# A change to a kernel

A Trainium2 kernel in raw Bass. Each change is traced through the code before it is run; then its result is given, and at the end why.

## The inputs

The reference program's inputs, by name, type and shape:

~~~text
dense_ctx: float32 [512, 16]
ids: int32 [512, 50]
tbl_0: float32 [1250, 16]
tbl_1: float32 [125000, 16]
tbl_2: float32 [12500, 16]
tbl_3: float32 [12500, 16]
tbl_4: float32 [12500, 16]
tbl_5: float32 [125000, 16]
tbl_6: float32 [125000, 16]
tbl_7: float32 [12500, 16]
tbl_8: float32 [1000, 16]
tbl_9: float32 [1250, 16]
tbl_10: float32 [1250, 16]
tbl_11: float32 [125000, 16]
tbl_12: float32 [1250, 16]
tbl_13: float32 [1000, 16]
tbl_14: float32 [1000, 16]
tbl_15: float32 [12500, 16]
tbl_16: float32 [125000, 16]
tbl_17: float32 [1250, 16]
tbl_18: float32 [12500, 16]
tbl_19: float32 [125000, 16]
tbl_20: float32 [1000, 16]
tbl_21: float32 [125000, 16]
tbl_22: float32 [1250, 16]
tbl_23: float32 [1250, 16]
tbl_24: float32 [125000, 16]
tbl_25: float32 [1250, 16]
tbl_26: float32 [12500, 16]
tbl_27: float32 [125000, 16]
tbl_28: float32 [125000, 16]
tbl_29: float32 [1250, 16]
tbl_30: float32 [125000, 16]
tbl_31: float32 [12500, 16]
tbl_32: float32 [125000, 16]
tbl_33: float32 [125000, 16]
tbl_34: float32 [1250, 16]
tbl_35: float32 [125000, 16]
tbl_36: float32 [1000, 16]
tbl_37: float32 [1000, 16]
tbl_38: float32 [12500, 16]
tbl_39: float32 [12500, 16]
tbl_40: float32 [12500, 16]
tbl_41: float32 [12500, 16]
tbl_42: float32 [1000, 16]
tbl_43: float32 [1250, 16]
tbl_44: float32 [1000, 16]
tbl_45: float32 [1250, 16]
tbl_46: float32 [1000, 16]
tbl_47: float32 [1250, 16]
tbl_48: float32 [1000, 16]
tbl_49: float32 [12500, 16]
W_top1: float32 [1241, 512]
b_top1: float32 [512]
W_top2: float32 [512, 256]
b_top2: float32 [256]
W_top3: float32 [256, 1]
~~~

## The kernel

This version passes the check below.

~~~python
import numpy as np
import concourse.bass as bass
from concourse import mybir
from contextlib import ExitStack
P = 128
FIELDS, DIM, BATCH = 50, 16, 512
GROUPS = P // DIM
LOCALS = BATCH // GROUPS
STEP = 4
STEPS = LOCALS // STEP
PER_STEP = STEP * GROUPS
GATHERED = 27
PICKED = FIELDS - GATHERED
LOW = 8
SHORT, LONG = 1000, 1250
SHORTS = 10
LONGS = PICKED - SHORTS
TABS = PICKED + LONGS
QUAD = 32
ON_ACT = [g for g in range(PICKED) if g%3==2]
ON_DVE = [g for g in range(PICKED) if g not in ON_ACT]
PER = 6
BATCHES = [range(g, min(g + PER, PICKED)) for g in range(0, PICKED, PER)]
LAST_ROWS = STEP * GATHERED
BLOCKS = -(-(STEPS - 1) * LAST_ROWS // P) + 1
BLOCK_OF = [-(-(k + 1) * LAST_ROWS // P) - 1 for k in range(STEPS - 1)] + [BLOCKS - 1]
EARLY = [*range(1, 9), 12]
H1, H2 = 512, 256
MS = H1 // P
K1 = 13
SETS = {"A": (0, 13), "B": (13, 26), "C": (26, 39), "D": (39, 50)}
LEFT = list(range(0, 50)) + list(range(0, 13))
RIGHT = list(range(13, 50)) + list(range(26, 50))
RCOL = 64
BANDS = {"A": (0, LEFT[0:39]), "D": (39, LEFT[39:63]),
         "B": (RCOL, RIGHT[0:37]), "C": (RCOL + 37, RIGHT[37:61])}
NL, NR = len(LEFT), len(RIGHT)
COLS = 13
WL, WR = 24, 26
SPARE = 125
CHUNKS = [range(0, 2), range(2, 6), range(6, 10), range(10, 14), range(14, 15), range(15, 16)]
GROUPED = [[0], [1], [2], [3], [4, 5]]
SPLIT = [2, 3]
PIECES = [slice(0, 5), slice(5, 9), slice(9, K1)]
def lower(k):
    return 6 if k in EARLY else 5
TAB_PARTS = [slice(0, 9), slice(9, PICKED), slice(PICKED, TABS)]
def field_order(sizes):
    order = sorted(range(len(sizes)), key=lambda f: (-sizes[f], f))
    return order[:GATHERED] + sorted(order[GATHERED:], key=lambda f: (sizes[f], f))
def w1_rows(order):
    pair, n = {}, 0
    for i in range(FIELDS):
        for j in range(i + 1, FIELDS):
            pair[(i, j)] = n
            n += 1
    rows = np.full((P, K1), -1, np.int64)
    for name, (lo, hi) in SETS.items():
        first, members = BANDS[name]
        for c in range(hi - lo):
            for r, m in enumerate(members):
                a, b = order[m], order[lo + c]
                key = (min(a, b), max(a, b))
                if key in pair:
                    rows[first + r, c] = pair.pop(key)
    assert not pair
    for k in range(DIM + 1):
        rows[SPARE + k % 3, k // 3] = n + k
    return rows
C_ID, C_FOLD, C_MASK, C_Q, C_QB, C_H, C_ALL = 0, 128, 192, 200, 202, 204, 205
def constants():
    c = np.zeros((P, C_ALL), np.float32)
    p = np.arange(P)
    c[:, C_ID:C_ID + P] = np.eye(P)
    for odd in range(2):
        c[p, C_FOLD + QUAD * odd + DIM * odd + p % DIM] = 1
    c[p, C_MASK + p // DIM] = 1
    c[:, C_Q], c[:, C_Q + 1] = p, -p
    c[:, C_QB], c[:, C_QB + 1] = P + p % QUAD, -(P + p % QUAD)
    c[:, C_H] = p // DIM
    return c
def build(nc, table, idx, offs, picked_ids, tabs_in, const_in, rest_in, zrow_in, corner_in, w1_in, w2_in, b2_in,
          w3_in, scratch, out):
    fp32, f32r = mybir.dt.float32, mybir.dt.float32r
    i32, u8 = mybir.dt.int32, mybir.dt.uint8
    ALU, ACT, AX = mybir.AluOpType, mybir.ActivationFunctionType, mybir.AxisListType
    with ExitStack() as ctx:
        def sb(name, shape, dt=fp32):
            return ctx.enter_context(nc.sbuf_tensor(name, shape, dt))
        def ps(name, shape):
            return ctx.enter_context(nc.psum_tensor(name, shape, fp32))
        def sem(name):
            return ctx.enter_context(nc.semaphore(name))
        ids = sb("ids", [P, BLOCKS * GROUPS], i32)
        off = sb("off", [P, BLOCKS * GROUPS], i32)
        rows = sb("rows", [P, BLOCKS * GROUPS], i32)
        emb = sb("emb", [P, BLOCKS, GROUPS * DIM])
        const = sb("const", [P, C_ALL])
        NF = PICKED * BATCH // P
        pid = sb("pid", [P, NF], i32)
        qh32 = sb("qh32", [P, 2, NF], i32)
        qh8 = sb("qh8", [P, 2, NF], u8)
        QB = -(-LONGS // 4)
        qb = sb("qb", [P, QB, BATCH], u8)
        w1 = sb("w1", [P, K1, H1])
        z = sb("z", [P, K1, BATCH])
        qh = z[:, :, :].rearrange("p k b -> p (k b)").bitcast(u8)[:, 0:2 * PICKED * BATCH]
        qh = qh.rearrange("p (a f b) -> p a f b", a=2, b=BATCH)
        flat = sb("flat", [P, (BLOCKS - 1) * P])
        xt = sb("xt", [P, STEPS, STEP, P])
        NBD = 2
        bd = sb("bd", [P, NBD, GROUPS, STEP, FIELDS])
        w2 = sb("w2", [P, MS, H2])
        b2 = sb("b2", [P, H2])
        w3 = sb("w3", [P, H2])
        h1 = sb("h1", [P, H1])
        h1s = sb("h1s", [P, MS, 64])
        h1t = sb("h1t", [P, 2, MS, P])
        h2 = sb("h2", [P, H2])
        h2w = sb("h2w", [P, H2])
        y = sb("y", [P, len(GROUPED)])
        tabs = w1[:, :, :].rearrange("p k n -> p (k n)")[:, 0:TABS * P].rearrange("p (g x) -> p g x", x=P)
        NOH, NMK = 4, 2 * PER
        with ExitStack() as picking:
            def early(name, shape, dt=fp32):
                return picking.enter_context(nc.sbuf_tensor(name, shape, dt))
            hi = early("hi", [P, TABS, P], f32r)
            lo = early("lo", [P, TABS, P], f32r)
            onehot = early("onehot", [P, NOH, BATCH], f32r)
            onehot_b = early("onehot_b", [P, 2, BATCH], f32r)
            apart = early("apart", [P, 2, BATCH])
            masked = early("masked", [P, NMK, BATCH])
        w1_hi = sb("w1_hi", [P, K1, H1], f32r)
        w1_lo = sb("w1_lo", [P, K1, H1], f32r)
        z_hi = sb("z_hi", [P, K1, P], f32r)
        z_lo = sb("z_lo", [P, K1, P], f32r)
        tr = ps("tr", [P, P])
        gram = ps("gram", [P, 2, STEP, 256])
        h1p = ps("h1p", [P, H1])
        h1tp = ps("h1tp", [P, MS, P])
        h2p = ps("h2p", [P, 512])
        pick = gram[:, :, :, :].rearrange("p a b n -> p (a b n)").rearrange("p (s n) -> p s n", n=BATCH)
        h1_of = [h1p] * (len(CHUNKS) - 1) + [gram[:, STEPS % 2, 0:2, :].rearrange("p b n -> p (b n)")]
        sums = [h1p[:, :], h1tp[:, :, :].rearrange("p m b -> p (m b)"), h2p[:, :], h1p[:, :]]
        ids_here, rows_ready = sem("ids_here"), sem("rows_ready")
        const_here, pid_here = sem("const_here"), sem("pid_here")
        tabs_here = [sem(f"tabs_here{i}") for i in range(3)]
        split, qh_ready, scratch_ready = sem("split"), sem("qh_ready"), sem("scratch_ready")
        qh_here = [sem(f"qh_here{i}") for i in range(len(BATCHES))]
        qb_here = sem("qb_here")
        hi_ready, lo_ready = sem("hi_ready"), sem("lo_ready")
        onehot_act, onehot_dve, onehot_b_ready = sem("onehot_act"), sem("onehot_dve"), sem("onehot_b_ready")
        apart_ready = sem("apart_ready")
        picked, masked_ready = sem("picked"), sem("masked_ready")
        summed, small_ready = sem("summed"), sem("small_ready")
        rest_here, w2_here = sem("rest_here"), sem("w2_here")
        w1_here = [sem(f"w1_here{i}") for i in range(len(PIECES))]
        w1_hi_ready, w1_lo_ready = sem("w1_hi_ready"), sem("w1_lo_ready")
        z_hi_ready, z_lo_ready = sem("z_hi_ready"), sem("z_lo_ready")
        gathered = [sem(f"gathered{j}") for j in range(BLOCKS)]
        turned, flat_ready, xt_ready = sem("turned"), sem("flat_ready"), sem("xt_ready")
        bd_low, bd_high, h1_added = sem("bd_low"), sem("bd_high"), sem("h1_added")
        gram_ready, z_d, z_c, z_a, z_b = [sem(n) for n in ("gram_ready", "z_d", "z_c", "z_a", "z_b")]
        h1_ready, h1_copied, h1_turned, h1t_ready = sem("h1_ready"), sem("h1_copied"), sem("h1_turned"), sem("h1t_ready")
        h2_ready, h2_biased, y_ready, stored = sem("h2_ready"), sem("h2_biased"), sem("y_ready"), sem("stored")
        block = ctx.enter_context(nc.Block())
        def samples(*chunks):
            return sum(len(CHUNKS[c]) for c in chunks) * PER_STEP
        def gram_at(first, n, k, width, at, cols):
            v = gram[first:first + n, k % 2, :, 0:GROUPS * width]
            return v.rearrange("p b (o j) -> p b o j", j=width)[:, :, :, at:at + cols]
        def z_at(first, n, k, cols):
            v = z[first:first + n, 0:cols, k * PER_STEP:(k + 1) * PER_STEP]
            return v.rearrange("p c (b o) -> p b o c", o=GROUPS)
        @block.gpsimd
        def _(pool):
            pool.wait_ge(rows_ready, 1)
            for k in range(BLOCKS):
                for o in range(GROUPS):
                    n = k * GROUPS + o
                    pool.indirect_dma_start(
                        out=emb[:, k, o * DIM:(o + 1) * DIM], out_offset=None, in_=table[:, :],
                        in_offset=bass.IndirectOffsetOnAxis(ap=rows[:, n:n + 1], axis=0)).then_inc(gathered[k], 16)
        @block.sync
        def _(sp):
            sp.dma_start(ids[:, :], idx).then_inc(ids_here, 16)
            sp.dma_start(off[:, :], offs).then_inc(ids_here, 16)
            sp.wait_ge(qh_ready, 1)
            sp.dma_start(scratch.rearrange("a (p x) -> p a x", p=P), qh8[:, :, :]).then_inc(scratch_ready, 16)
            sp.wait_ge(scratch_ready, 16)
            fields = scratch.rearrange("a (f b) -> a f b", b=BATCH)
            for i, f in enumerate(BATCHES):
                f = slice(f[0], f[-1] + 1)
                sp.dma_start(qh[:, :, f, :], fields[:, f, :].partition_broadcast(P)).then_inc(qh_here[i], 16)
                if i < 2:
                    sp.dma_start(tabs[:, TAB_PARTS[i + 1], :], tabs_in[:, TAB_PARTS[i + 1], :]).then_inc(tabs_here[i + 1], 16)
                if i == 0:
                    for j in range(P // QUAD):
                        own = fields[0, SHORTS + j:PICKED:4, :]
                        sp.dma_start(qb[QUAD * j:QUAD * (j + 1), 0:own.shape[0], :],
                                     own.partition_broadcast(QUAD)).then_inc(qb_here, 16)
            sp.wait_ge(lo_ready, 3)
            for i, part in enumerate(PIECES):
                sp.dma_start(w1[:, part, :], w1_in[:, part, :]).then_inc(w1_here[i], 16)
            sp.dma_start(w2[:, :, :], w2_in).then_inc(w2_here, 16)
            sp.dma_start(b2[:, :], b2_in.partition_broadcast(P)).then_inc(w2_here, 16)
            sp.dma_start(w3[:, :], w3_in.partition_broadcast(P)).then_inc(w2_here, 16)
            sp.wait_ge(masked_ready, PICKED)
            sp.dma_start(z[SPARE:P, :, :], rest_in).then_inc(rest_here, 16)
            sp.dma_start(z[NL:NL + 1, :, :], zrow_in).then_inc(rest_here, 16)
            sp.dma_start(z[39:NL, 11:13, :], corner_in).then_inc(rest_here, 16)
            for i, chunks in enumerate(GROUPED):
                sp.wait_ge(y_ready, i + 1)
                at, n = CHUNKS[chunks[0]][0] * PER_STEP, samples(*chunks)
                sp.dma_start(out[at:at + n, :], y[0:n, i:i + 1]).then_inc(stored, 16)
            sp.wait_ge(stored, 16 * len(GROUPED))
        @block.tensor
        def _(pe):
            def pick_rows(g):
                if g in ON_ACT:
                    pe.wait_ge(onehot_act, ON_ACT.index(g) + 1)
                else:
                    pe.wait_ge(onehot_dve, ON_DVE.index(g) + 1)
                pe.wait_ge(lo_ready, 1 if g < 9 else 2 if g < SHORTS else 3)
                if g >= 4:
                    pe.wait_ge(masked_ready, g - 3)
                terms = [(hi, g, onehot[:, g % NOH, :]), (lo, g, onehot[:, g % NOH, :])]
                if g >= SHORTS:
                    b = g - SHORTS
                    pe.wait_ge(onehot_b_ready, b // 4 + 1)
                    terms += [(hi, PICKED + b, onehot_b[:, b // 4 % 2, :]), (lo, PICKED + b, onehot_b[:, b // 4 % 2, :])]
                for i, (part, at, moving) in enumerate(terms):
                    mm = nc.tensor.matmul(pick[:, g % 4, :], part[:, at, :], moving,
                                          start=i == 0, stop=i == len(terms) - 1)
                mm.then_inc(picked, 1)
            def add_up(t):
                n = len(BATCHES[t])
                pe.wait_ge(masked_ready, BATCHES[t][-1] + 1)
                if t == 3:
                    pe.wait_ge(small_ready, 1)
                first = t % 2 * PER
                for odd in range(2):
                    for j in range(GROUPS // 2):
                        o = 2 * j + odd
                        mm = nc.tensor.matmul(
                            sums[t][QUAD * j:QUAD * (j + 1), 0:n * LOCALS],
                            const[:, C_FOLD + QUAD * odd:C_FOLD + QUAD * (odd + 1)],
                            masked[:, first:first + n, o * LOCALS:(o + 1) * LOCALS], start=odd == 0, stop=odd == 1)
                mm.then_inc(summed, 1)
            def turn_step(k):
                j = BLOCK_OF[k]
                if k and j == BLOCK_OF[k - 1]:
                    return
                pe.wait_ge(gathered[j], 16 * GROUPS)
                if j:
                    pe.wait_ge(flat_ready, j)
                nc.tensor.transpose(tr[:, :], emb[:, j, :], const[:, C_ID:C_ID + P]).then_inc(turned, 1)
            def top1(c, start=0, stop=K1):
                n = samples(c)
                at = CHUNKS[c][0] * PER_STEP
                ways = P // n
                if start == 0:
                    pe.wait_ge(z_a, CHUNKS[c][-1] + 1)
                    pe.wait_ge(z_b, CHUNKS[c][-1] + 1)
                    if 0 < c < len(CHUNKS) - 1:
                        pe.wait_ge(h1_copied, c)
                if c == 0 and start == 0:
                    pe.wait_ge(rest_here, 48)
                    for i in range(len(PIECES)):
                        pe.wait_ge(w1_here[i], 16)
                for k in range(start, stop):
                    w = k % ways
                    if c not in SPLIT:
                        mm = nc.tensor.matmul(h1_of[c][n * w:n * (w + 1), :], z[:, k, at:at + n], w1[:, k, :],
                                              start=k < ways, stop=k + ways >= K1)
                        continue
                    for i, part in enumerate(PIECES):
                        if k == part.start:
                            pe.wait_ge(z_lo_ready, len(PIECES) * SPLIT.index(c) + i + 1)
                            if c == SPLIT[0]:
                                pe.wait_ge(w1_lo_ready, part.stop)
                    nc.tensor.matmul(h1p[:, :], z_lo[:, k, :], w1_hi[:, k, :], start=k == 0, stop=False)
                    nc.tensor.matmul(h1p[:, :], z_hi[:, k, :], w1_lo[:, k, :], start=False, stop=False)
                    mm = nc.tensor.matmul(h1p[:, :], z_hi[:, k, :], w1_hi[:, k, :], start=False, stop=k == K1 - 1)
                if stop == K1:
                    mm.then_inc(h1_ready, 1)
            def turn(c):
                pe.wait_ge(h1_copied, c + 1)
                if c:
                    pe.wait_ge(h1t_ready, c)
                for m in range(MS):
                    mm = nc.tensor.transpose(h1tp[:, m, :], h1[:, m * P:(m + 1) * P], const[:, C_ID:C_ID + P])
                mm.then_inc(h1_turned, 1)
            def top2(i, start=0, stop=MS):
                n = samples(*GROUPED[i])
                if start == 0:
                    if i == 0:
                        pe.wait_ge(w2_here, 48)
                    else:
                        pe.wait_ge(h2_biased, i)
                    pe.wait_ge(h1t_ready, GROUPED[i][-1] + 1)
                for m in range(start, stop):
                    mm = nc.tensor.matmul(h2p[0:n, 0:H2], h1t[:, i % 2, m, 0:n], w2[:, m, :], start=m == 0, stop=m == MS - 1)
                if stop == MS:
                    mm.then_inc(h2_ready, 1)
            def multiply(k):
                pe.wait_ge(bd_low, k + 1)
                pe.wait_ge(bd_high, k + 1)
                if k >= 2:
                    pe.wait_ge(z_a, k - 1)
                    pe.wait_ge(z_b, k - 1)
                for b in range(STEP):
                    nc.tensor.matmul(gram[0:NL, k % 2, b, 0:GROUPS * WL], xt[:, k, b, 0:NL],
                                     bd[:, k % NBD, :, b, FIELDS - WL:FIELDS], start=True, stop=True)
                    mm = nc.tensor.matmul(gram[RCOL:RCOL + NR, k % 2, b, 0:GROUPS * WR], xt[:, k, b, RCOL:RCOL + NR],
                                          bd[:, k % NBD, :, b, 0:WR], start=True, stop=True)
                mm.then_inc(gram_ready, 1)
            pe.wait_ge(const_here, 16)
            for g in range(PICKED):
                pick_rows(g)
                if g % PER == 1 and g > PER:
                    add_up(g // PER - 1)
            turn_step(0)
            add_up(len(BATCHES) - 1)
            middle = {9: [(top1, 1, 10, 12)], 10: [(top1, 2, 0, 3)], 11: [(top1, 2, 5, 8)],
                      13: [(top1, 2, 10), (turn, 2)], 14: [(top1, 3, 4, 8)], 15: [(turn, 3), (top1, 4, 0, 8)]}
            after = {2: [(top1, 0, 0, 4)], 3: [(top1, 0, 4, 8)], 4: [(top1, 0, 8)], 5: [(turn, 0)],
                     6: [(top1, 1, 0, 4)], 7: [(top2, 0), (top1, 1, 4, 8)], 8: [(top1, 1, 8, 10)],
                     9: [(top1, 1, 12), (turn, 1)],
                     10: [(top2, 1), (top1, 2, 3, 5)], 11: [(top1, 2, 8, 9)], 12: [(top1, 2, 9, 10)],
                     13: [(top2, 2), (top1, 3, 0, 4)], 14: [(top1, 3, 8)],
                     15: [(top1, 4, 8), (top1, 5, 0, 4), (turn, 4), (top1, 5, 4), (top2, 3, 0, 2), (turn, 5),
                          (top2, 3, 2), (top2, 4)]}
            for k in range(STEPS):
                if k and k not in EARLY:
                    turn_step(k)
                if k + 1 in EARLY:
                    turn_step(k + 1)
                for stage, *what in middle.get(k, []):
                    stage(*what)
                multiply(k)
                for stage, *what in after.get(k, []):
                    stage(*what)
        @block.scalar
        def _(act):
            act.dma_start(pid[:, :], picked_ids).then_inc(pid_here, 16)
            act.dma_start(const[:, :], const_in).then_inc(const_here, 16)
            act.dma_start(tabs[:, TAB_PARTS[0], :], tabs_in[:, TAB_PARTS[0], :]).then_inc(tabs_here[0], 16)
            def tables(i):
                act.wait_ge(tabs_here[i], 16)
                nc.scalar.copy(hi[:, TAB_PARTS[i], :], tabs[:, TAB_PARTS[i], :]).then_inc(hi_ready, 1)
            def one_hot(g):
                i = ON_ACT.index(g)
                act.wait_ge(qh_here[g // PER], 16)
                if i >= 2:
                    act.wait_ge(onehot_act, i - 1)
                nc.scalar.activation(apart[:, i % 2, :], qh[:, 0, g, :], ACT.Abs,
                                     bias=const[:, C_Q + 1:C_Q + 2]).then_inc(apart_ready, 1)
                if g >= NOH:
                    act.wait_ge(picked, g - NOH + 1)
                act.wait_ge(apart_ready, i + 1)
                nc.scalar.activation(onehot[:, g % NOH, :], apart[:, i % 2, :], ACT.Relu,
                                     bias=1.0, scale=-1.0).then_inc(onehot_act, 1)
            def place_sums(t):
                act.wait_ge(summed, t + 1)
                n, at = len(BATCHES[t]), BATCHES[t][0]
                src = sums[t][:, 0:n * LOCALS].rearrange("p (f b) -> p b f", b=LOCALS)
                for to in (GATHERED, RCOL + GATHERED - 13, RCOL + 37 + GATHERED - 26):
                    dst = xt[:, :, :, to + at:to + at + n].rearrange("p k b f -> p (k b) f")
                    cp = nc.scalar.copy(dst, src)
                cp.then_inc(small_ready, 1)
            def split_w1(*blocks):
                for k in blocks:
                    if k in (0, 5, 9):
                        act.wait_ge(w1_here[(0, 5, 9).index(k)], 16)
                    nc.scalar.copy(w1_hi[:, k, :], w1[:, k, :]).then_inc(w1_hi_ready, 1)
            tables(0)
            act.wait_ge(const_here, 16)
            for g in range(PICKED):
                if g in ON_ACT:
                    one_hot(g)
                if g in (2, 5):
                    tables(1 + (g == 5))
                if g % PER == 4 and g > PER:
                    place_sums(g // PER - 1)
            def place_left(k):
                j = BLOCK_OF[k]
                new = k == 0 or j > BLOCK_OF[k - 1]
                if new:
                    act.wait_ge(turned, j + 1)
                if j < BLOCKS - 1:
                    if new:
                        nc.scalar.copy(flat[:, j * P:(j + 1) * P], tr[:, :]).then_inc(flat_ready, 1)
                    act.wait_ge(flat_ready, j + 1)
                    src = flat[:, k * LAST_ROWS:(k + 1) * LAST_ROWS]
                else:
                    src = tr[:, 0:LAST_ROWS]
                src = src.rearrange("p (b f) -> p b f", f=GATHERED)
                nc.scalar.copy(xt[:, k, :, 0:GATHERED], src)
                nc.scalar.copy(xt[:, k, :, FIELDS:FIELDS + 13], src[:, :, 0:13]).then_inc(xt_ready, 1)
                return src
            def lay_out(k, src):
                nc.scalar.copy(xt[:, k, :, RCOL:RCOL + GATHERED - 13], src[:, :, 13:])
                nc.scalar.copy(xt[:, k, :, RCOL + 37:RCOL + 37 + GATHERED - 26], src[:, :, 26:])
                if k >= NBD:
                    act.wait_ge(gram_ready, k - NBD + 1)
                act.wait_ge(xt_ready, k + 1)
                for o in range(lower(k), GROUPS):
                    cp = nc.scalar.mul(bd[:, k % NBD, o, :, :], xt[:, k, :, COLS:COLS + FIELDS],
                                       const[:, C_MASK + o:C_MASK + o + 1])
                cp.then_inc(bd_high, 1)
            def copy_h1(c):
                act.wait_ge(h1_ready, c + 1)
                if c:
                    act.wait_ge(h1_turned, c)
                nc.scalar.copy(h1[:, :], h1_of[c][:, :]).then_inc(h1_copied, 1)
            def split_z(c):
                at = CHUNKS[c][0] * PER_STEP
                if c > SPLIT[0]:
                    act.wait_ge(h1_ready, c)
                act.wait_ge(z_b, CHUNKS[c][-1] + 1)
                act.wait_ge(z_a, CHUNKS[c][-1] + 1)
                for i in range(len(PIECES)):
                    nc.scalar.copy(z_hi[:, PIECES[i], :], z[:, PIECES[i], at:at + P]).then_inc(z_hi_ready, 1)
            middle = {3: [(split_w1, 0)], 4: [(split_w1, 1)], 5: [(split_w1, 2)], 6: [(split_w1, 3, 4)],
                      7: [(split_w1, 5, 6)], 8: [(split_w1, 7, 8, 9)], 9: [(split_w1, 10, 11, 12)],
                      13: [(copy_h1, 2)]}
            after = {4: [(copy_h1, 0)], 9: [(copy_h1, 1), (split_z, 2)], 13: [(split_z, 3)], 14: [(copy_h1, 3)],
                     15: [(copy_h1, 4), (copy_h1, 5)]}
            first = place_left(0)
            for t in range(len(BATCHES)):
                if PER * (t + 1) + 4 >= PICKED:
                    place_sums(t)
            act.wait_ge(small_ready, len(BATCHES))
            lay_out(0, first)
            for k in range(STEPS):
                if k and k not in EARLY:
                    lay_out(k, place_left(k))
                if k + 1 in EARLY:
                    lay_out(k + 1, place_left(k + 1))
                for stage, *what in middle.get(k, []):
                    stage(*what)
                act.wait_ge(gram_ready, k + 1)
                nc.scalar.copy(z_at(96, RCOL + NR - 96, k, COLS),
                               gram_at(96, RCOL + NR - 96, k, WR, COLS, COLS)).then_inc(z_c, 1)
                act.wait_ge(z_d, k + 1)
                nc.scalar.copy(z_at(0, 39, k, COLS), gram_at(0, 39, k, WL, 11, COLS)).then_inc(z_a, 1)
                for stage, *what in after.get(k, []):
                    stage(*what)
        @block.vector
        def _(dve):
            dve.wait_ge(ids_here, 32)
            nc.vector.tensor_tensor(rows[:, :], ids[:, :], off[:, :], ALU.add).then_inc(rows_ready, 1)
            dve.wait_ge(pid_here, 16)
            nc.vector.tensor_scalar(qh32[:, 0, :], pid[:, :], 3, None, ALU.logical_shift_right).then_inc(split, 1)
            nc.vector.tensor_scalar(qh32[:, 1, :], pid[:, :], LOW - 1, None, ALU.bitwise_and).then_inc(split, 1)
            dve.wait_ge(split, 2)
            nc.vector.tensor_copy(qh8[:, :, :], qh32[:, :, :]).then_inc(qh_ready, 1)
            def rest_of_tables(i):
                dve.wait_ge(hi_ready, i + 1)
                nc.vector.tensor_tensor(lo[:, TAB_PARTS[i], :], tabs[:, TAB_PARTS[i], :],
                                        hi[:, TAB_PARTS[i], :].bitcast(fp32), ALU.subtract).then_inc(lo_ready, 1)
            rest_of_tables(0)
            dve.wait_ge(const_here, 16)
            def mask(g):
                dve.wait_ge(picked, g + 1)
                if g >= NMK:
                    dve.wait_ge(summed, g // PER - 1)
                nc.vector.scalar_tensor_tensor(out=masked[:, g % NMK, :], in0=qh[:, 1, g, :],
                                               scalar=const[:, C_H:C_H + 1], in1=pick[:, g % 4, :],
                                               op0=ALU.is_equal, op1=ALU.mult).then_inc(masked_ready, 1)
            def split_w1(*blocks):
                for k in blocks:
                    dve.wait_ge(w1_hi_ready, k + 1)
                    nc.vector.tensor_tensor(w1_lo[:, k, :], w1[:, k, :], w1_hi[:, k, :].bitcast(fp32),
                                            ALU.subtract).then_inc(w1_lo_ready, 1)
            for g in range(PICKED):
                if g % PER == 0:
                    dve.wait_ge(qh_here[g // PER], 16)
                if g >= SHORTS and (g - SHORTS) % 4 == 0:
                    b = (g - SHORTS) // 4
                    if b == 0:
                        dve.wait_ge(qb_here, 64)
                    if b >= 2:
                        dve.wait_ge(picked, SHORTS + 4 * (b - 1))
                    n = QUAD * min(4, LONGS - 4 * b)
                    nc.vector.tensor_scalar(onehot_b[0:n, b % 2, :], qb[0:n, b, :], const[0:n, C_QB:C_QB + 1], None,
                                            ALU.is_equal).then_inc(onehot_b_ready, 1)
                if g in ON_DVE:
                    if g >= NOH:
                        dve.wait_ge(picked, g - NOH + 1)
                    nc.vector.tensor_scalar(onehot[:, g % NOH, :], qh[:, 0, g, :], const[:, C_Q:C_Q + 1], None,
                                            ALU.is_equal).then_inc(onehot_dve, 1)
                if g >= 2:
                    mask(g - 2)
                if g in (4, 7):
                    rest_of_tables(1 + (g == 7))
            mask(PICKED - 2)
            mask(PICKED - 1)
            dve.wait_ge(small_ready, len(BATCHES))
            def spread(k):
                dve.wait_ge(xt_ready, k + 1)
                if k >= NBD:
                    dve.wait_ge(gram_ready, k - NBD + 1)
                shape = [P, lower(k), STEP, FIELDS]
                cols = xt[:, k, :, COLS:COLS + FIELDS].unsqueeze(1).to_broadcast(shape)
                own = const[:, C_MASK:C_MASK + lower(k)].unsqueeze(2).unsqueeze(3).to_broadcast(shape)
                nc.vector.tensor_tensor(bd[:, k % NBD, 0:lower(k)], cols, own, ALU.mult).then_inc(bd_low, 1)
            added = [0]
            def relu_h1(c):
                i = [c in chunks for chunks in GROUPED].index(True)
                n, at = samples(c), samples(*[d for d in GROUPED[i] if d < c])
                dve.wait_ge(h1_turned, c + 1)
                if i >= 2 and not at:
                    dve.wait_ge(h2_ready, i - 1)
                src = h1tp[:, :, 0:n]
                if n <= P // 2:
                    parts = h1tp[:, :, :].rearrange("p m (w n) -> p m n w", n=n)
                    src = h1s[:, :, 0:n]
                    nc.vector.tensor_reduce(src, parts, AX.X, ALU.add).then_inc(h1_added, 1)
                    added[0] += 1
                    dve.wait_ge(h1_added, added[0])
                nc.vector.tensor_scalar(h1t[:, i % 2, :, at:at + n], src, 0.0, None, ALU.max).then_inc(h1t_ready, 1)
            def last(i):
                n = samples(*GROUPED[i])
                dve.wait_ge(h2_ready, i + 1)
                if i == 0:
                    dve.wait_ge(w2_here, 48)
                else:
                    dve.wait_ge(y_ready, i)
                nc.vector.tensor_tensor(h2[0:n, :], h2p[0:n, 0:H2], b2[0:n, :], ALU.add).then_inc(h2_biased, 1)
                dve.wait_ge(h2_biased, i + 1)
                nc.vector.scalar_tensor_tensor(out=h2w[0:n, :], in0=h2[0:n, :], scalar=0.0, in1=w3[0:n, :],
                                               op0=ALU.max, op1=ALU.mult, accum_out=y[0:n, i:i + 1]).then_inc(y_ready, 1)
            def split_z(c):
                if c > SPLIT[0]:
                    dve.wait_ge(h1_ready, c)
                at = CHUNKS[c][0] * PER_STEP
                for i in range(len(PIECES)):
                    dve.wait_ge(z_hi_ready, len(PIECES) * SPLIT.index(c) + i + 1)
                    nc.vector.tensor_tensor(z_lo[:, PIECES[i], :], z[:, PIECES[i], at:at + P], z_hi[:, PIECES[i], :].bitcast(fp32),
                                            ALU.subtract).then_inc(z_lo_ready, 1)
            middle = {10: [(relu_h1, 1)], 13: [(relu_h1, 2)], 14: [(last, 2)], 15: [(relu_h1, 3)]}
            after = {3: [(split_w1, 0)], 4: [(split_w1, 1)], 5: [(relu_h1, 0), (split_w1, 2)],
                     6: [(split_w1, 3, 4)], 7: [(last, 0), (split_w1, 5, 6)], 8: [(split_w1, 7, 8, 9)],
                     9: [(split_z, 2), (split_w1, 10, 11, 12)], 10: [(last, 1)],
                     13: [(split_z, 3)], 15: [(relu_h1, 4), (relu_h1, 5), (last, 3), (last, 4)]}
            spread(0)
            for k in range(STEPS):
                if k and k not in EARLY:
                    spread(k)
                if k + 1 in EARLY:
                    spread(k + 1)
                for stage, *what in middle.get(k, []):
                    stage(*what)
                dve.wait_ge(gram_ready, k + 1)
                nc.vector.tensor_copy(z_at(QUAD, NL - QUAD, k, 11), gram_at(QUAD, NL - QUAD, k, WL, 0, 11)).then_inc(z_d, 1)
                dve.wait_ge(z_c, k + 1)
                nc.vector.tensor_copy(z_at(RCOL, 37, k, COLS), gram_at(RCOL, 37, k, WR, 0, COLS)).then_inc(z_b, 1)
                for stage, *what in after.get(k, []):
                    stage(*what)
def kernel(**inputs):
    import concourse.bacc as bacc
    from concourse.bass_utils import run_bass_kernel_spmd as run
    nc = bacc.Bacc("TRN2", target_bir_lowering=False, num_devices=1)
    tables = [np.asarray(inputs[f"tbl_{f}"]) for f in range(FIELDS)]
    sizes = [t.shape[0] for t in tables]
    order = field_order(sizes)
    assert [sizes[f] for f in order[GATHERED:]] == [SHORT] * SHORTS + [LONG] * LONGS
    ids = np.asarray(inputs["ids"])
    mine = ids.reshape(LOCALS, GROUPS, FIELDS)[..., order[:GATHERED]].transpose(0, 2, 1).reshape(-1, GROUPS)
    starts = np.cumsum([0] + [sizes[f] for f in order[:GATHERED - 1]]).astype(np.int32)
    begin = np.tile(starts, LOCALS)
    idx = np.zeros((BLOCKS * P, GROUPS), np.int32)
    offs = np.zeros((BLOCKS * P, GROUPS), np.int32)
    for at, rows in ((0, slice(0, -LAST_ROWS)), ((BLOCKS - 1) * P, slice(-LAST_ROWS, None))):
        n = len(begin[rows])
        idx[at:at + n] = mine[rows]
        offs[at:at + n] = begin[rows, None]
    idx, offs = (np.ascontiguousarray(a.reshape(BLOCKS, P, GROUPS).transpose(1, 0, 2)).reshape(P, -1) for a in (idx, offs))
    picked_ids = np.ascontiguousarray(
        ids.reshape(LOCALS, GROUPS, FIELDS)[..., order[GATHERED:]].transpose(2, 1, 0)).reshape(P, -1)
    tabs = np.zeros((P, TABS, LOW * DIM), np.float32)
    for g, f in enumerate(order[GATHERED:]):
        wide = np.zeros((2 * P * LOW, DIM), np.float32)
        wide[:sizes[f]] = tables[f]
        wide = wide.reshape(2, P, LOW * DIM)
        tabs[:, g] = wide[0]
        if g >= SHORTS:
            b = g - SHORTS
            tabs[QUAD * (b % 4):QUAD * (b % 4 + 1), PICKED + b] = wide[1, :QUAD]
    dense = np.asarray(inputs["dense_ctx"])
    rest = np.zeros((3, K1, BATCH), np.float32)
    for k in range(DIM):
        rest[k % 3, k // 3] = dense[:, k]
    rest[DIM % 3, DIM // 3] = 1.0
    w = np.concatenate([np.asarray(inputs["W_top1"]), np.asarray(inputs["b_top1"])[None], np.zeros((1, H1), np.float32)])
    arrays = {
        "table": np.concatenate([tables[f] for f in order[:GATHERED]], axis=0),
        "idx": idx,
        "offs": offs,
        "picked_ids": picked_ids,
        "tabs": tabs,
        "const": constants(),
        "rest": rest,
        "zrow": np.zeros((1, K1, BATCH), np.float32),
        "corner": np.zeros((NL - 39, 2, BATCH), np.float32),
        "w1": np.ascontiguousarray(w[w1_rows(order)]),
        "w2": np.ascontiguousarray(np.asarray(inputs["W_top2"]).reshape(MS, P, H2).transpose(1, 0, 2)),
        "b2": np.asarray(inputs["b_top2"]),
        "w3": np.ascontiguousarray(np.asarray(inputs["W_top3"]).reshape(-1)),
    }
    aps = [nc.dram_tensor("in_" + n, a.shape, mybir.dt.from_np(a.dtype), kind="ExternalInput").ap()
           for n, a in arrays.items()]
    scratch = nc.dram_tensor("scratch", (2, PICKED * BATCH), mybir.dt.uint8, kind="Internal").ap()
    out = nc.dram_tensor("out", (BATCH, 1), mybir.dt.float32, kind="ExternalOutput").ap()
    build(nc, *aps, scratch, out)
    r = run(nc, [{"in_" + n: a for n, a in arrays.items()}], core_ids=[0])
    return r.results[0]["out"]
~~~

## The check

Each version is built for the chip and then run in the instruction-level simulator with its race detector on. The run must end, and the outputs must be finite and agree with the reference within bounds. A version can fail by a data race, a semaphore race, a deadlock, NaN or inf, wrong values, a read of memory that it has not written, or a refusal by the build. The simulator fills memory that was never written with NaN and refuses most reads of bytes that still belong to an earlier tile.

## Change 1, to the kernel above

~~~diff
--- before.py
+++ after.py
@@ -118,6 +118,7 @@
         h1t = sb("h1t", [P, 2, MS, P])
         h2 = sb("h2", [P, H2])
         h2w = sb("h2w", [P, H2])
+        ones = sb("ones", [1, P])
         y = sb("y", [P, len(GROUPED)])
         tabs = w1[:, :, :].rearrange("p k n -> p (k n)")[:, 0:TABS * P].rearrange("p (g x) -> p g x", x=P)
         NOH, NMK = 4, 2 * PER
@@ -141,6 +142,7 @@
         h2p = ps("h2p", [P, 512])
         pick = gram[:, :, :, :].rearrange("p a b n -> p (a b n)").rearrange("p (s n) -> p s n", n=BATCH)
         h1_of = [h1p] * (len(CHUNKS) - 1) + [gram[:, STEPS % 2, 0:2, :].rearrange("p b n -> p (b n)")]
+        h2_of = [h2p] * (len(GROUPED) - 1) + [gram[:, STEPS % 2, 2, :]]
         sums = [h1p[:, :], h1tp[:, :, :].rearrange("p m b -> p (m b)"), h2p[:, :], h1p[:, :]]
         ids_here, rows_ready = sem("ids_here"), sem("rows_ready")
         const_here, pid_here = sem("const_here"), sem("pid_here")
@@ -163,6 +165,7 @@
         gram_ready, z_d, z_c, z_a, z_b = [sem(n) for n in ("gram_ready", "z_d", "z_c", "z_a", "z_b")]
         h1_ready, h1_copied, h1_turned, h1t_ready = sem("h1_ready"), sem("h1_copied"), sem("h1_turned"), sem("h1t_ready")
         h2_ready, h2_biased, y_ready, stored = sem("h2_ready"), sem("h2_biased"), sem("y_ready"), sem("stored")
+        ones_ready = sem("ones_ready")
         block = ctx.enter_context(nc.Block())
         def samples(*chunks):
             return sum(len(CHUNKS[c]) for c in chunks) * PER_STEP
@@ -269,10 +272,17 @@
                     for i in range(len(PIECES)):
                         pe.wait_ge(w1_here[i], 16)
                 for k in range(start, stop):
-                    w = k % ways
                     if c not in SPLIT:
-                        mm = nc.tensor.matmul(h1_of[c][n * w:n * (w + 1), :], z[:, k, at:at + n], w1[:, k, :],
-                                              start=k < ways, stop=k + ways >= K1)
+                        spare = ways > 1 and K1 % ways == 1
+                        if spare and k == ways:
+                            for w in range(ways):
+                                cols = slice(w * H1 // ways, (w + 1) * H1 // ways)
+                                nc.tensor.matmul(h1_of[c][n * w:n * (w + 1), cols], z[:, K1 - 1, at:at + n],
+                                                 w1[:, K1 - 1, cols], start=False, stop=False)
+                        if not (spare and k == K1 - 1):
+                            w = k % ways
+                            mm = nc.tensor.matmul(h1_of[c][n * w:n * (w + 1), :], z[:, k, at:at + n], w1[:, k, :],
+                                                  start=k < ways, stop=k + ways >= K1 - spare)
                         continue
                     for i, part in enumerate(PIECES):
                         if k == part.start:
@@ -296,13 +306,18 @@
                 if start == 0:
                     if i == 0:
                         pe.wait_ge(w2_here, 48)
-                    else:
+                    elif i < len(GROUPED) - 1:
                         pe.wait_ge(h2_biased, i)
                     pe.wait_ge(h1t_ready, GROUPED[i][-1] + 1)
                 for m in range(start, stop):
-                    mm = nc.tensor.matmul(h2p[0:n, 0:H2], h1t[:, i % 2, m, 0:n], w2[:, m, :], start=m == 0, stop=m == MS - 1)
+                    mm = nc.tensor.matmul(h2_of[i][0:n, 0:H2], h1t[:, i % 2, m, 0:n], w2[:, m, :],
+                                          start=m == 0 and i < len(GROUPED) - 1, stop=m == MS - 1)
                 if stop == MS:
                     mm.then_inc(h2_ready, 1)
+            def start_with_bias():
+                pe.wait_ge(ones_ready, 1)
+                n = samples(*GROUPED[-1])
+                nc.tensor.matmul(h2_of[-1][0:n, :], ones[:, 0:n], b2[0:1, :], start=True, stop=False)
             def multiply(k):
                 pe.wait_ge(bd_low, k + 1)
                 pe.wait_ge(bd_high, k + 1)
@@ -329,7 +344,7 @@
                      9: [(top1, 1, 12), (turn, 1)],
                      10: [(top2, 1), (top1, 2, 3, 5)], 11: [(top1, 2, 8, 9)], 12: [(top1, 2, 9, 10)],
                      13: [(top2, 2), (top1, 3, 0, 4)], 14: [(top1, 3, 8)],
-                     15: [(top1, 4, 8), (top1, 5, 0, 4), (turn, 4), (top1, 5, 4), (top2, 3, 0, 2), (turn, 5),
+                     15: [(top1, 4, 8), (top1, 5, 0, 4), (turn, 4), (top1, 5, 4), (start_with_bias,), (top2, 3, 0, 2), (turn, 5),
                           (top2, 3, 2), (top2, 4)]}
             for k in range(STEPS):
                 if k and k not in EARLY:
@@ -425,8 +440,7 @@
             middle = {3: [(split_w1, 0)], 4: [(split_w1, 1)], 5: [(split_w1, 2)], 6: [(split_w1, 3, 4)],
                       7: [(split_w1, 5, 6)], 8: [(split_w1, 7, 8, 9)], 9: [(split_w1, 10, 11, 12)],
                       13: [(copy_h1, 2)]}
-            after = {4: [(copy_h1, 0)], 9: [(copy_h1, 1), (split_z, 2)], 13: [(split_z, 3)], 14: [(copy_h1, 3)],
-                     15: [(copy_h1, 4), (copy_h1, 5)]}
+            after = {4: [(copy_h1, 0)], 9: [(copy_h1, 1), (split_z, 2)], 13: [(split_z, 3)], 15: [(copy_h1, 4), (copy_h1, 5)]}
             first = place_left(0)
             for t in range(len(BATCHES)):
                 if PER * (t + 1) + 4 >= PICKED:
@@ -449,6 +463,7 @@
                     stage(*what)
         @block.vector
         def _(dve):
+            nc.vector.memset(ones[:, :], 1.0).then_inc(ones_ready, 1)
             dve.wait_ge(ids_here, 32)
             nc.vector.tensor_tensor(rows[:, :], ids[:, :], off[:, :], ALU.add).then_inc(rows_ready, 1)
             dve.wait_ge(pid_here, 16)
@@ -507,6 +522,10 @@
                 own = const[:, C_MASK:C_MASK + lower(k)].unsqueeze(2).unsqueeze(3).to_broadcast(shape)
                 nc.vector.tensor_tensor(bd[:, k % NBD, 0:lower(k)], cols, own, ALU.mult).then_inc(bd_low, 1)
             added = [0]
+            def copy_h1(c):
+                dve.wait_ge(h1_ready, c + 1)
+                dve.wait_ge(h1_turned, c)
+                nc.vector.tensor_copy(h1[:, :], h1_of[c][:, :]).then_inc(h1_copied, 1)
             def relu_h1(c):
                 i = [c in chunks for chunks in GROUPED].index(True)
                 n, at = samples(c), samples(*[d for d in GROUPED[i] if d < c])
@@ -528,9 +547,13 @@
                     dve.wait_ge(w2_here, 48)
                 else:
                     dve.wait_ge(y_ready, i)
-                nc.vector.tensor_tensor(h2[0:n, :], h2p[0:n, 0:H2], b2[0:n, :], ALU.add).then_inc(h2_biased, 1)
-                dve.wait_ge(h2_biased, i + 1)
-                nc.vector.scalar_tensor_tensor(out=h2w[0:n, :], in0=h2[0:n, :], scalar=0.0, in1=w3[0:n, :],
+                if i < len(GROUPED) - 1:
+                    nc.vector.tensor_tensor(h2[0:n, :], h2p[0:n, 0:H2], b2[0:n, :], ALU.add).then_inc(h2_biased, 1)
+                    dve.wait_ge(h2_biased, i + 1)
+                    biased = h2[0:n, :]
+                else:
+                    biased = h2_of[i][0:n, :]
+                nc.vector.scalar_tensor_tensor(out=h2w[0:n, :], in0=biased, scalar=0.0, in1=w3[0:n, :],
                                                op0=ALU.max, op1=ALU.mult, accum_out=y[0:n, i:i + 1]).then_inc(y_ready, 1)
             def split_z(c):
                 if c > SPLIT[0]:
@@ -544,7 +567,8 @@
             after = {3: [(split_w1, 0)], 4: [(split_w1, 1)], 5: [(relu_h1, 0), (split_w1, 2)],
                      6: [(split_w1, 3, 4)], 7: [(last, 0), (split_w1, 5, 6)], 8: [(split_w1, 7, 8, 9)],
                      9: [(split_z, 2), (split_w1, 10, 11, 12)], 10: [(last, 1)],
-                     13: [(split_z, 3)], 15: [(relu_h1, 4), (relu_h1, 5), (last, 3), (last, 4)]}
+                     13: [(split_z, 3)], 14: [(copy_h1, 3)],
+                     15: [(relu_h1, 4), (relu_h1, 5), (last, 3), (last, 4)]}
             spread(0)
             for k in range(STEPS):
                 if k and k not in EARLY:
~~~

### Trace

1. The diff in order.
- New SBUF tensor `ones` [1, 128] fp32, 512 bytes per partition.
- `h2_of`: last group goes to `gram[:, STEPS % 2, 2, :]`, the rest stay in `h2p`.
- New semaphore `ones_ready`.
- `top1`: for `spare` chunks, block k=12 is cut by columns over the ways and issued at `k == ways`.
- `top2`: writes `h2_of[i]`; the last group drops the `h2_biased` wait and its `start`.
- `start_with_bias`: K=1 matmul of `ones` and `b2`, placed after `top1(5, 4)`.
- ACT loses `copy_h1(3)`; DVE gains it after step 14.
- DVE: `memset` of `ones` first; `last(4)` reads PSUM directly, with no `h2_biased` increment.

2. Space. BLOCKS = ceil(1620/128)+1 = 14. Lasting tensors in bytes: ids/off/rows 1344, emb 7168, const 820, pid 368, qh32 736, qh8 184, qb 2048, w1 26624, z 26624, flat 6656, xt 32768, bd 12800, w2 4096, b2 and w3 2048, h1 2048, h1s 1024, h1t 4096, h2 and h2w 2048, ones 512, y 20: total 134032. The `picking` scope: hi and lo 36864, onehot 8192, onehot_b 4096, apart 4096, masked 24576: 77824. The later overlay is 53248 + 13312 = 66560, smaller. The peak is 211856. The Trainium skill's SBUF page puts usable space at about 208 KiB, so about 1,000 bytes remain. Rounding a few odd sizes (820, 368, 184, 20) to 32 adds about 48. It fits, though narrowly. The overlay and the early tensors shift by the same amount, so their aliasing is unchanged.

3. `top1` columns. PER_STEP = 32. Chunk 0 has n=64, ways=2, 13%2=1, spare. Chunk 1 has n=128, ways=1, not spare. Chunks 2 and 3 are in SPLIT and skip the new branch. Chunks 4 and 5 have n=32, ways=4, 13%4=1, spare.
Chunk 0: k=0 and 1 start w=0 and 1. At k=2 the loop adds `z[:, 12, at:at+n]` times columns 0:256 into rows 0:64, and columns 256:512 into rows 64:128. k=12 is then skipped. `relu_h1` sums the ways for `n <= P // 2`, so each column gets block 12 exactly once. Chunks 4 and 5 do the same at k=4 with four 128-column slices.

4. Could a slice land before its quadrant's `start`, or a later `start` erase it? `start=k < ways` covers k=0..ways-1, all issued before k==ways. Each way owns whole quadrants (64 or 32 rows), and PSUM clearing is per bank and quadrant. TensorE matmuls run in program order, by the Trainium skill's TensorE page. Stops become `k + ways >= 12`: k=10,11 or k=8..11, after all slices. Closed by `start=k < ways`.

5. Is `mm` defined and last when `stop == K1`? The closing calls are (0, 8), (4, 8) and (5, 4); each ends its issued work with k=11, which sets `mm`. In (5, 4) the slices run at its first trip. `mm.then_inc(h1_ready, 1)` therefore follows every matmul of the chunk. Reads of block 12 are covered by `z_a` and `z_b` at start==0, by `rest_here` 48, and by all three `w1_here` waits at chunk 0.

6. The new PSUM home. STEPS=16, so the slot is 0, and `gram[:, 0, 2, :]` is the first half of gram's second bank. `h1_of[5]` is `gram[:, 0, 0:2, :]`, the first bank. Is a step-14 read of gram slot 0 still running? `top1(5, 0, 4)` waits `z_a` and `z_b` >= 16. z_a follows `act.wait_ge(z_d, k + 1)` and z_b follows `dve.wait_ge(z_c, k + 1)`, so all four readers of steps 14 and 15 are finished. Step 15 used slot 1. While ACT's `copy_h1(5)` reads the first bank, PE writes the second: no bank shared.

7. The bias matmul. n = samples(4, 5) = 64. lhsT is `ones[:, 0:64]` and rhs is `b2[0:1, :]`, both fp32 in SBUF, from partition 0, K=1; the output is [64, 256], within a bank. `ones` is written by the DVE memset and awaited by `pe.wait_ge(ones_ready, 1)`. `b2` is awaited by PE in `top2(0)`, `pe.wait_ge(w2_here, 48)`, at step 7, much earlier on the same queue. `start=True` clears the second bank over quadrants 0 and 1 and sets bits on all 256 columns. `top2(3)` and the transposes between write h2p and h1tp, other banks, so those bits survive. All four `top2(4)` matmuls with start False then add to the bias; m=3 stops the group. The broadcast matches the old `b2` addition row for row.

8. The dropped wait. Must `top2(4)` still wait for `last(3)`? `last(3)` reads h2p, while `top2(4)` writes gram, so the old conflict is gone. `top2(3)` still waits `h2_biased` >= 3, from `last(2)`. h1t slot 0 for group 4: `relu_h1(4)` waits `h2_ready` >= 3, after `top2(2)` read it; `top2(4)` waits `h1t_ready` >= 6. `h2_biased` now ends at 4, and the largest wait is in `last(3)`, value 4. No wait is orphaned.

9. `last(4)`: waits `h2_ready` >= 5 and `y_ready` >= 4. in0 is PSUM [64, 256], in1 `w3` is SBUF, so there is one PSUM input, which the PSUM page allows VectorE. The scalar is an immediate, and h2w is SBUF, its earlier use closed by y_ready. max(h2, 0)*w3 is the old arithmetic. The `y[0:64, 4:5]` store follows y_ready 5.

10. Two engines now increment `h1_copied`: ACT for c=0,1,2,4,5 and DVE for c=3. Can a wait be met by the wrong one? DVE's copy waits `h1_turned` >= 3, which comes from `turn(2)`, itself behind `h1_copied` >= 3. ACT's `copy_h1(4)` waits `h1_turned` >= 4, from `turn(3)`, behind `h1_copied` >= 4. Thus increments 3, 4, 5 form one chain and no two can swap. The same chain orders the writes of `h1` against the transposes that read it.

11. h1p around the DVE copy. It waits `h1_ready` >= 4, after `top1(3)`. `top1(4)` writes h1p only after `h1_copied` >= 4. No ACT access to h1p falls between `copy_h1(2)` and that. The copy is PSUM to SBUF, legal for VectorE.

12. Deadlock at steps 14 and 15. DVE after 14 needs `top1(3, 8)`, issued by PE after `multiply(14)`, with `split_z(3)` done by DVE after 13. Nothing there needs DVE's `spread(15)`. PE's middle 15 `turn(3)` then has `h1_copied` 4 and `h1t_ready` 3 from `relu_h1(2)`. DVE reaches `relu_h1(3)` with h1_turned 4 coming before `multiply(15)`; `spread(15)` precedes it. ACT's `copy_h1(4)` follows `top1(4, 8)`; `turn(4)` needs h1t_ready 4, from `relu_h1(3)`. `turn(5)` needs h1_copied 6 and h1t_ready 5. `last(3)` and `last(4)` follow both relus in DVE order, and PE needs nothing from them. No cycle.

13. No fault stands. The riskiest new access is the bias and `top2(4)` write into gram's second bank; `pe.wait_ge(z_b, CHUNKS[c][-1] + 1)` with its z_a partner closes it. The shared `h1_copied` is chained by `h1_turned`. The residue of doubt is the SBUF margin of about 1,000 bytes. The forecast is that the version passes.

Verdict before the run: it passes the check (chance of passing: 88 in 100).

### Result

The version passed the check.

## Why change 1 passed

A near version failed with a data race:

~~~text
PsumBankConflict: PSUM bank conflict (core 0): DVE READ(gram) and the earlier Activation READ(gram) both use PSUM bank 1, partitions 0-31, and nothing orders them: the earlier instruction is Activation instruction #204 and engine DVE is only synchronized with Activation instructions through #203.
Prior Instruction I-1426 : ACT TensorCopy wait:S[h1_turned]>=5 out=[dt.float32@h1_set:[[512, 128], [1, 256]]] in=[dt.float32@gram_set:[[2048, 128], [1, 256]]]  update:S[h1_copied]++1
Current Instruction I-1728 : DVE TensorCopy wait:S[h1_turned]>=5 out=[dt.float32@h1_set+256:[[512, 128], [1, 256]]] in=[dt.float32@gram_set+256:[[2048, 128], [1, 256]]]  update:S[h1_copied]++1
~~~

From that version to this one (the hunks that bear on the fault; 2 others are left out):

~~~diff
--- before.py
+++ after.py
@@ -426,9 +425,9 @@
                                        const[:, C_MASK + o:C_MASK + o + 1])
                 cp.then_inc(bd_high, 1)
-            def copy_h1(c, cols=slice(0, H1)):
+            def copy_h1(c):
                 act.wait_ge(h1_ready, c + 1)
                 if c:
                     act.wait_ge(h1_turned, c)
-                nc.scalar.copy(h1[:, cols], h1_of[c][:, cols]).then_inc(h1_copied, 1)
+                nc.scalar.copy(h1[:, :], h1_of[c][:, :]).then_inc(h1_copied, 1)
             def split_z(c):
                 at = CHUNKS[c][0] * PER_STEP
@@ -442,5 +441,5 @@
                       7: [(split_w1, 5, 6)], 8: [(split_w1, 7, 8, 9)], 9: [(split_w1, 10, 11, 12)],
                       13: [(copy_h1, 2)]}
-            after = {4: [(copy_h1, 0)], 9: [(copy_h1, 1), (split_z, 2)], 13: [(split_z, 3)], 15: [(copy_h1, 4), (copy_h1, 5, HALVES[0])]}
+            after = {4: [(copy_h1, 0)], 9: [(copy_h1, 1), (split_z, 2)], 13: [(split_z, 3)], 15: [(copy_h1, 4), (copy_h1, 5)]}
             first = place_left(0)
             for t in range(len(BATCHES)):
@@ -524,8 +523,8 @@
                 nc.vector.tensor_tensor(bd[:, k % NBD, 0:lower(k)], cols, own, ALU.mult).then_inc(bd_low, 1)
             added = [0]
-            def copy_h1(c, cols=slice(0, H1)):
+            def copy_h1(c):
                 dve.wait_ge(h1_ready, c + 1)
                 dve.wait_ge(h1_turned, c)
-                nc.vector.tensor_copy(h1[:, cols], h1_of[c][:, cols]).then_inc(h1_copied, 1)
+                nc.vector.tensor_copy(h1[:, :], h1_of[c][:, :]).then_inc(h1_copied, 1)
             def relu_h1(c):
                 i = [c in chunks for chunks in GROUPED].index(True)
@@ -570,5 +569,5 @@
                      9: [(split_z, 2), (split_w1, 10, 11, 12)], 10: [(last, 1)],
                      13: [(split_z, 3)], 14: [(copy_h1, 3)],
-                     15: [(relu_h1, 4), (copy_h1, 5, HALVES[1]), (relu_h1, 5), (last, 3), (last, 4)]}
+                     15: [(relu_h1, 4), (relu_h1, 5), (last, 3), (last, 4)]}
             spread(0)
             for k in range(STEPS):
~~~

The easiest break is two engines reading one PSUM bank. The change moves `copy_h1(3)` to DVE while ACT keeps the other chunks, but each bank and quadrant still has one reader at a time. DVE's copy out of `h1p` waits `dve.wait_ge(h1_turned, c)`, with c=3. That follows `turn(2)`, which waited for ACT's copy of chunk 2. ACT's copy of chunk 4 waits `h1_turned` >= 4, after `turn(3)`, which waited for DVE's copy. For chunk 5, one ACT instruction reads all of `h1_of[5]`, in gram's first bank.

The near version split that last copy: `(copy_h1, 5, HALVES[0])` on ACT and `(copy_h1, 5, HALVES[1])` on DVE. The message names the pair, I-1426 and I-1728. Both wait `h1_turned` >= 5 and neither waits for the other, so the two READs of bank 1, partitions 0-31, are unordered. Disjoint columns do not separate them.

The rule comes from the message and from the Trainium skill's PSUM page, which counts ScalarE read against VectorE read on one bank and quadrant as a collision, disjoint columns included. The undivided `nc.scalar.copy(h1[:, :], h1_of[c][:, :])` on ACT avoids it.

On a chip. No chip run of this version is shown, and a pass in the simulator leaves that open.

The trace in hindsight. The forecast was right. Step 11 with step 10 decided it: the chain of `h1_copied` and `h1_turned` lets only one engine read `h1p` at a time. Step 6 adds that ACT alone copies gram's first bank while PE writes the second. Recounted: 134032 lasting bytes, 77824 in the early scope, 211856 in all, about 1,000 left of about 208 KiB; closing trips end at k=11; `h2_biased` ends at 4. The open doubt, the narrow SBUF margin, is settled for the build, which took the kernel. No step rested on left-out lines.

To carry over. When a PSUM evacuation is moved to or shared with another engine, check by bank and quadrant that a semaphore orders the two engines' accesses, two reads at disjoint columns included.
